# A change to a kernel

A Trainium2 kernel in Tile for eight cores. Each change is traced through the code before it is run; then its result is given, and at the end why.

## The inputs

From the reference program:

~~~python
kernel_name = 'mk_xattn_ffn_d1_seqx_r8_02cea0'
~~~

The reference program's inputs, by name, type and shape, before any split over the cores:

~~~text
x: bfloat16 [32, 56, 128]
ctx_1024: bfloat16 [32, 1500, 128]
L0_xattn_Wq: bfloat16 [128, 128]
L0_xattn_bq: bfloat16 [128]
L0_xattn_Wk: bfloat16 [128, 128]
L0_xattn_bk: bfloat16 [128]
L0_xattn_Wv: bfloat16 [128, 128]
L0_xattn_bv: bfloat16 [128]
L0_ffn_Wq: bfloat16 [16, 64, 128]
L0_ffn_Wk: bfloat16 [16, 64, 128]
L0_ffn_Wv: bfloat16 [8, 64, 128]
L0_ffn_Ws: bfloat16 [16, 8, 128]
L0_ffn_Wd: bfloat16 [16, 8, 128]
L0_ffn_Wo: bfloat16 [8, 128, 64]
~~~

## The kernel

This version passes the check below.

~~~python
import contextlib
import numpy as np
import ml_dtypes
import concourse.bass as bass
import concourse.tile as tile
from concourse import mybir
BF = mybir.dt.bfloat16
F32 = mybir.dt.float32
ACTF = mybir.ActivationFunctionType
OP = mybir.AluOpType
AX = mybir.AxisListType
B, T, C = 4, 56, 128
NK, KP, KT = 1500, 125, 12
H, DH, E = 16, 64, 8
HP = H // 2
G = 7
EPS = 1e-5
def input_shard_spec():
    ax = ("core_a", "core_b", "hbm")
    return {"x": (ax, None, None), "ctx_1024": (ax, None, None)}
def _constants():
    p = np.arange(128)
    ident = np.eye(128)
    dv = ((p[:, None] % 64) // 8 == np.arange(128)[None, :] // 16)
    dy = (p[:, None] // 16 == np.arange(64)[None, :] // 8)
    par = (p[:, None] // 64 == np.arange(2)[None, :])
    grp = (p[:, None] // 8 == np.arange(16)[None, :])
    t8 = (p[:, None] % 8 == np.arange(8)[None, :])
    return np.concatenate([ident, dv, dy, par, grp, t8], axis=1).astype(ml_dtypes.bfloat16)
NCST = 128 + 128 + 64 + 2 + 16 + 8
def kernel(tc: tile.TileContext, ins: dict, outs: list) -> None:
    nc = tc.nc
    out = outs[0]
    te, ve, se, gp = nc.tensor, nc.vector, nc.scalar, nc.gpsimd
    const_dram = nc.inline_tensor(_constants(), name="xffn_consts")
    with contextlib.ExitStack() as ctx:
        sb = ctx.enter_context(tc.tile_pool(name="sb", bufs=1))
        ps = ctx.enter_context(tc.tile_pool(name="ps", bufs=1, space=bass.MemoryType.PSUM))
        def sbt(shape, dt, name):
            return sb.tile(shape, dt, name=name, tag=name, bufs=1)
        def psT(p, shape, dt=F32):
            return ps.tile(shape, dt, name=f"psT{p}", tag=f"psT{p}", bufs=4)
        evac_n = [0]
        def evac(out_, in_):
            evac_n[0] += 1
            if evac_n[0] % 2:
                ve.tensor_copy(out_, in_)
            else:
                se.copy(out_, in_)
        xt = sbt([128, 2, C], BF, "xt")
        ve.memset(xt[:], 0.0)
        warm = sbt([128, 512], BF, "warm")
        ve.memset(warm[:], 0.0)
        cst = sbt([128, NCST], BF, "cst")
        ident = cst[:, 0:128]
        dv = cst[:, 128:256]
        dy = cst[:, 256:320]
        par2 = cst[:, 320:322]
        grp = cst[:, 322:338]
        t8m = cst[:, 338:346]
        wq = sbt([128, C], BF, "wq")
        wk = sbt([128, C], BF, "wk")
        wv = sbt([128, C], BF, "wv")
        bq = sbt([128, 1], BF, "bq")
        bvb = sbt([128, C], BF, "bvb")
        ctxs = [sbt([KP, KT, C], BF, f"ctx{b}") for b in range(B)]
        fq = sbt([128, 8, C], BF, "fq")
        fk = sbt([128, 8, C], BF, "fk")
        fv = sbt([128, 4, C], BF, "fv")
        fg = sbt([128, 2, C], BF, "fg")
        fo = sbt([128, E, DH], BF, "fo")
        def load_ctx(b):
            nc.sync.dma_start(out=ctxs[b][:], in_=ins["ctx_1024"][b].rearrange("(p t) c -> p t c", t=KT))
        xv = ins["x"].rearrange("(p s) t c -> s t p c", s=2)
        nc.sync.dma_start(out=wq[:], in_=ins["L0_xattn_Wq"][:])
        nc.sync.dma_start(out=wk[:], in_=ins["L0_xattn_Wk"][:])
        for s in range(2):
            nc.scalar.dma_start(out=xt[s * 64:s * 64 + T], in_=xv[s])
        nc.sync.dma_start(out=cst[:], in_=const_dram[:])
        nc.gpsimd.dma_start(out=bq[:], in_=ins["L0_xattn_bq"][:].unsqueeze(1))
        mhalf = sbt([128, 2], F32, "mhalf")
        gp.memset(mhalf[:], -0.5)
        for b in range(B):
            load_ctx(b)
        nc.gpsimd.dma_start(out=wv[:], in_=ins["L0_xattn_Wv"][:])
        nc.gpsimd.dma_start(out=bvb[:], in_=ins["L0_xattn_bv"][:].partition_broadcast(128))
        nc.sync.dma_start(out=fq[:], in_=ins["L0_ffn_Wq"].rearrange("(n a) d c -> (a d) n c", a=2))
        nc.sync.dma_start(out=fk[:], in_=ins["L0_ffn_Wk"].rearrange("(n a) d c -> (a d) n c", a=2))
        nc.sync.dma_start(out=fg[:, 0], in_=ins["L0_ffn_Ws"].rearrange("h e c -> (h e) c"))
        nc.sync.dma_start(out=fg[:, 1], in_=ins["L0_ffn_Wd"].rearrange("h e c -> (h e) c"))
        nc.sync.dma_start(out=fv[:], in_=ins["L0_ffn_Wv"].rearrange("(n a) d c -> (a d) n c", a=2))
        nc.sync.dma_start(out=fo[:], in_=ins["L0_ffn_Wo"].rearrange("e f d -> f e d"))
        for i in range(8):
            w_ps = psT(i % 2, [128, 512])
            te.matmul(w_ps[:], warm[:, :128], warm[:], start=True, stop=True)
        P_, FP, vT_, yT_ = [], [], [], []
        for p in range(2):
            t = sbt([128, KT, 128], BF, f"P{p}")
            gp.memset(t[:, :, KP:], 0.0)
            P_.append(t)
            t = sbt([128, H, 64], BF, f"FP{p}")
            gp.memset(t[:, :, T:], 0.0)
            FP.append(t)
            t = sbt([128, H, 64], BF, f"vT{p}")
            gp.memset(t[:, :, T:], 0.0)
            vT_.append(t)
            t = sbt([128, 4, 2, 64], BF, f"yT{p}")
            gp.memset(t[:, :, :, T:], 0.0)
            yT_.append(t)
        m_ps = psT(0, [128, C])
        te.matmul(m_ps[:], wq[:], wk[:], start=True, stop=True)
        m_sb = sbt([128, C], BF, "m_sb")
        se.copy(m_sb[:], m_ps[:])
        bqk_ps = psT(1, [128, 1])
        te.matmul(bqk_ps[:], wk[:], bq[:], start=True, stop=True)
        bqk = sbt([128, 1], F32, "bqk")
        se.copy(bqk[:], bqk_ps[:])
        xn = sbt([128, 2, C], BF, "xn")
        xnT = sbt([128, 2, 128], BF, "xnT")
        qp = sbt([128, 2, 128], BF, "qp")
        ag = sbt([128, 2, 2], F32, "ag_a")
        rs = sbt([128, 2], F32, "rs_a")
        for p in range(2):
            st = sbt([128, 6], F32, f"st_a{p}")
            ve.bn_stats(st[:], xt[:, p])
            ve.bn_aggr(ag[:, p], st[:])
        ve.tensor_scalar(rs[:], ag[:, :, 1], EPS, None, op0=OP.add)
        gp.tensor_tensor(out=rs[:], in0=rs[:], in1=mhalf[:], op=OP.pow)
        for p in range(2):
            ve.tensor_scalar(xn[:, p], xt[:, p], ag[:, p, 0:1], rs[:, p:p + 1], op0=OP.subtract, op1=OP.mult)
        t_ps = psT(0, [128, 2, 128], BF)
        for p in range(2):
            te.transpose(t_ps[:, p], xn[:, p], ident)
        ve.tensor_copy(xnT[:], t_ps[:])
        q_ps = psT(1, [128, 2, 128])
        te.matmul(q_ps[:], m_sb[:], xnT[:], start=True, stop=True)
        ve.tensor_scalar(qp[:], q_ps[:], bqk[:], None, op0=OP.add)
        wvT = sbt([128, 128], BF, "wvT")
        xb = sbt([128, 2, C], F32, "xb")
        x2 = sbt([128, 2, C], F32, "x2")
        res = sbt([128, 2, C], BF, "res")
        def prep_xattn():
            wvT_ps = psT(1, [128, 128], BF)
            te.transpose(wvT_ps[:], wv[:], ident)
            se.copy(wvT[:], wvT_ps[:])
            for p in range(2):
                gp.tensor_tensor(out=xb[:, p], in0=xt[:, p], in1=bvb[:], op=OP.add)
        def xattn(p):
            cT = [sbt([128, NK], BF, f"ctxT{2 * p + s}") for s in range(2)]
            for s in range(2):
                for half in range(2):
                    t_ps = psT(p, [128, 6, 128], BF)
                    for i in range(6):
                        te.transpose(t_ps[:, i, :KP], ctxs[2 * p + s][:, half * 6 + i], ident[:KP, :KP])
                    evac(cT[s][:, half * 750:half * 750 + 750].rearrange("c (t k) -> c t k", k=KP), t_ps[:, :, :KP])
                yield
            m3 = sbt([128, 3], F32, f"m3{p}")
            s_pss = []
            for n in range(3):
                s_ps = psT(p, [128, 4, KP])
                s_pss.append(s_ps)
                for s in range(2):
                    te.matmul(s_ps[s * 64:s * 64 + 64], qp[:, p, s * 64:s * 64 + 64],
                              cT[s][:, n * 500:(n + 1) * 500], start=True, stop=True)
                ve.tensor_reduce(m3[:, n:n + 1], s_ps[:], axis=AX.XY, op=OP.max)
            nm = sbt([128, 1], F32, f"nmA{p}")
            ve.tensor_reduce(nm[:], m3[:], axis=AX.X, op=OP.max, negate=True)
            yield
            P = P_[p]
            sm3 = sbt([128, 3], F32, f"sm3{p}")
            PT = sbt([128, KT, 128], BF, f"PT{p}")
            for n in range(3):
                se.activation(P[:, n * 4:n * 4 + 4, :KP], s_pss[n][:], ACTF.Exp, bias=nm[:], accum_out=sm3[:, n:n + 1])
                pt_ps = psT(p, [128, 4, 128], BF)
                for i in range(4):
                    te.transpose(pt_ps[:, i], P[:, n * 4 + i], ident)
                ve.tensor_copy(PT[:, n * 4:n * 4 + 4], pt_ps[:])
            yield
            o_ps = psT(p, [128, 2, 64])
            for s in range(2):
                for t in range(KT):
                    te.matmul(o_ps[:, s], ctxs[2 * p + s][:, t], PT[:KP, t, s * 64:s * 64 + 64],
                              start=(s == 0 and t == 0), stop=(t == KT - 1), skip_group_check=True)
            oT = sbt([128, 128], BF, f"oT{p}")
            se.copy(oT[:], o_ps[:].rearrange("c s t -> c (s t)"))
            sm = sbt([128, 1], F32, f"sm{p}")
            ve.tensor_reduce(sm[:], sm3[:], axis=AX.X, op=OP.add)
            ve.reciprocal(sm[:], sm[:])
            v_ps = psT(p, [128, C])
            te.matmul(v_ps[:], oT[:], wvT[:], start=True, stop=True)
            ve.scalar_tensor_tensor(out=x2[:, p], in0=v_ps[:], scalar=sm[:], in1=xb[:, p], op0=OP.mult, op1=OP.add)
            yield
        aT = sbt([128, H, C], BF, "aT")
        fvT = sbt([128, 4, 128], BF, "fvT")
        fvTe = fvT[:].rearrange("c n (a d) -> c (n a) d", a=2)
        fgT = sbt([128, 2, 128], BF, "fgT")
        foT = sbt([128, 4, 128], BF, "foT")
        def prep_ffn():
            t_ps = psT(1, [128, 2, 128], BF)
            for i in range(2):
                te.transpose(t_ps[:, i], fg[:, i], ident)
            ve.tensor_copy(fgT[:], t_ps[:])
            t_ps = psT(1, [128, 4, 128], BF)
            for i in range(4):
                te.transpose(t_ps[:, i], fv[:, i], ident)
            ve.tensor_scalar(fvT[:], t_ps[:], 0.5, None, op0=OP.mult)
            yield
            for n in range(2):
                a_ps = [psT(par, [128, 4, C]) for par in range(2)]
                for i in range(8):
                    h = n * 8 + i
                    r = slice((h % 2) * 64, (h % 2) * 64 + 64)
                    te.matmul(a_ps[h % 2][:, i // 2], fk[r, h // 2], fq[r, h // 2], start=True, stop=True)
                ve.tensor_scalar(aT[:, n * 8 + 1:n * 8 + 8:2], a_ps[1][:], DH ** -0.5, None, op0=OP.mult)
                se.mul(aT[:, n * 8:n * 8 + 8:2], a_ps[0][:], DH ** -0.5)
                yield
            t_ps = psT(1, [128, 4, 128], BF)
            for i in range(4):
                te.transpose(t_ps[:, i], fo[:, 2 * i:2 * i + 2].rearrange("f a d -> f (a d)"), ident)
            ve.tensor_copy(foT[:], t_ps[:])
            yield
        def ffn(p):
            xT = sbt([128, 2, 64], BF, f"xT{p}")
            x2n = sbt([128, C], BF, f"x2n{p}")
            st = sbt([128, 6], F32, f"st_f{p}")
            ag = sbt([128, 2], F32, f"ag_f{p}")
            rs = sbt([128, 1], F32, f"rs_f{p}")
            ve.bn_stats(st[:], x2[:, p])
            ve.bn_aggr(ag[:], st[:])
            ve.tensor_scalar(rs[:], ag[:, 1:2], EPS, None, op0=OP.add)
            gp.tensor_tensor(out=rs[:], in0=rs[:], in1=mhalf[:, :1], op=OP.pow)
            ve.tensor_scalar(x2n[:], x2[:, p], ag[:, 0:1], rs[:], op0=OP.subtract, op1=OP.mult)
            t_ps = psT(p, [128, 128], BF)
            te.transpose(t_ps[:], x2n[:], ident)
            ve.tensor_copy(xT[:].rearrange("c s t -> c (s t)"), t_ps[:])
            xTf = xT[:].rearrange("c s t -> c (s t)")
            xTc = xT[:, :, :T]
            yield
            g_ps = psT(p, [128, 2, H, E])
            te.matmul(g_ps[:].rearrange("t k h e -> t (k h e)"), xTf, fgT[:].rearrange("c k f -> c (k f)"), start=True, stop=True)
            g = sbt([128, 2, H, E], F32, f"g{p}")
            se.copy(g[:], g_ps[:])
            th = sbt([128, H, E], F32, f"th{p}")
            se.activation(th[:], g_ps[:, 0], ACTF.Tanh, scale=0.5)
            H2 = 2 * H
            gk = g[:].rearrange("t k h e -> t (k h) e")
            def tt(shape, a, b, op, nm):
                o = sbt(shape, F32, f"tt{nm}{p}")
                ve.tensor_tensor(out=o[:], in0=a, in1=b, op=op)
                return o
            hi = tt([128, H2, 4], gk[:, :, :4], gk[:, :, 4:], OP.max, "a")
            lo = tt([128, H2, 4], gk[:, :, :4], gk[:, :, 4:], OP.min, "b")
            h2 = tt([128, H2, 2], hi[:, :, :2], hi[:, :, 2:], OP.max, "c")
            c2 = tt([128, H2, 2], hi[:, :, :2], hi[:, :, 2:], OP.min, "d")
            l2 = tt([128, H2, 2], lo[:, :, :2], lo[:, :, 2:], OP.max, "e")
            l2b = tt([128, H2, 2], l2[:], c2[:], OP.max, "f")
            c1 = tt([128, H2, 1], h2[:, :, :1], h2[:, :, 1:], OP.min, "g")
            l1 = tt([128, H2, 1], l2b[:, :, :1], l2b[:, :, 1:], OP.max, "h")
            m2 = tt([128, H2, 1], l1[:], c1[:], OP.max, "i")
            sel = sbt([128, H2, E], BF, f"sel{p}")
            ve.tensor_tensor(out=sel[:], in0=gk, in1=m2[:].to_broadcast([128, H2, E]), op=OP.is_ge)
            mix = sbt([128, E, H], BF, f"mix{p}")
            ve.scalar_tensor_tensor(out=mix[:].rearrange("t e h -> t h e"), in0=th[:], scalar=1.0, in1=sel[:, :H], op0=OP.add, op1=OP.mult)
            mixR = sbt([128, 8, H], BF, f"mixR{p}")
            selR = sbt([128, 16, E], BF, f"selR{p}")
            mixD = nc.dram_tensor(f"mix_dram{p}", [128, E, H], BF)
            selD = nc.dram_tensor(f"sel_dram{p}", [128, H, E], BF)
            nc.sync.dma_start(out=mixD[:], in_=mix[:])
            nc.sync.dma_start(out=mixR[:], in_=mixD[:].rearrange("(a w) e h -> (w e) a h", w=16))
            nc.sync.dma_start(out=selD[:], in_=sel[:, H:])
            nc.sync.dma_start(out=selR[:], in_=selD[:].rearrange("(a t) h e -> (t h) a e", t=8))
            yield
            pr_ps = psT(p, [128, E, T])
            for e in range(E):
                for s in range(2):
                    te.matmul(pr_ps[s * 64:s * 64 + 64, e], fvTe[:, e], xTc[:, s], start=True, stop=True)
            prT = sbt([128, T, E], BF, f"prT{p}")
            ve.tensor_copy(prT[:].rearrange("k t e -> k e t"), pr_ps[:])
            wT = sbt([128, H, 2, T], BF, f"wT{p}")
            for n in range(4):
                w_ps = psT(p, [128, 4, 2, T])
                for i in range(4):
                    te.matmul(w_ps[:, i], aT[:, n * 4 + i], xTc, start=True, stop=True)
                if n == 1:
                    ve.tensor_copy(wT[:, n * 4:n * 4 + 4], w_ps[:])
                else:
                    se.copy(wT[:, n * 4:n * 4 + 4], w_ps[:])
            yield
            pe_ps = psT(p, [128, 4, 128], BF)
            for gi in range(4):
                nt = min(16, T - gi * 16)
                te.transpose(pe_ps[:nt * 8, gi], prT[:, gi * 16:gi * 16 + nt].rearrange("k t e -> k (t e)"), ident)
            pe = sbt([128, 4, 128], BF, f"pe{p}")
            ve.tensor_copy(pe[:, :3], pe_ps[:, :3])
            se.copy(pe[:64, 3], pe_ps[:64, 3])
            nm = sbt([128, H], BF, f"nmF{p}")
            s_pss = []
            for a in range(2):
                s_ps = psT(p, [128, 8, T])
                s_pss.append(s_ps)
                for s in range(2):
                    te.matmul(s_ps[s * 64:s * 64 + 64], xT[:, s], wT[:, a * 8:a * 8 + 8, s], start=True, stop=False, skip_group_check=True)
                with nc.allow_low_precision(reason="row max rounded to bf16"):
                    ve.tensor_reduce(nm[:, a * 8:a * 8 + 8], s_ps[:], axis=AX.X, op=OP.max, negate=True)
            yield
            for a in range(2):
                te.matmul(s_pss[a][:], ident, nm[:, a * 8:a * 8 + 8].unsqueeze(2).to_broadcast([128, 8, T]), start=False, stop=True,
                          skip_group_check=True)
                se.activation(FP[p][:, a * 8:a * 8 + 8, :T], s_pss[a][:], ACTF.Exp)
            PT = sbt([128, HP, 2, 64], BF, f"FPT{p}")
            for a in range(2):
                pt_ps = psT(p, [128, 4, 128], BF)
                for i in range(4):
                    te.transpose(pt_ps[:, i], FP[p][:, a * 8 + 2 * i:a * 8 + 2 * i + 2].rearrange("k h j -> k (h j)"), ident)
                ve.tensor_copy(PT[:, a * 4:a * 4 + 4].rearrange("k a s i -> k a (s i)"), pt_ps[:])
            yield
            mb = sbt([128, 8, 8, H], BF, f"mb{p}")
            ve.tensor_tensor(out=mb[:], in0=mixR[:].unsqueeze(2).to_broadcast([128, 8, 8, H]),
                             in1=dv.rearrange("p (t h) -> p t h", h=H).unsqueeze(1).to_broadcast([128, 8, 8, H]), op=OP.mult)
            vT_ps = [psT(p, [128, 4, 8, H]) for _ in range(2)]
            for gi in range(G):
                half = slice((gi % 2) * 64, (gi % 2) * 64 + 64)
                for s in range(2):
                    te.matmul(vT_ps[gi % 2][s * 64:s * 64 + 64, gi // 2], pe[half, gi // 2, s * 64:s * 64 + 64],
                              mb[half, s * 4 + gi // 2].rearrange("p t h -> p (t h)"), start=True, stop=True)
            vT = vT_[p]
            vTv = vT[:, :, :T].rearrange("k h (g t) -> k g t h", t=8)
            ve.tensor_copy(vTv[:, 0::2], vT_ps[0][:])
            se.copy(vTv[:, 1::2], vT_ps[1][:, :3])
            v = sbt([128, HP, 128], BF, f"v{p}")
            for a in range(2):
                v_ps = psT(p, [128, 4, 128], BF)
                for i in range(4):
                    hp = a * 4 + i
                    te.transpose(v_ps[:, i], vT[:, 2 * hp:2 * hp + 2].rearrange("k h t -> k (h t)"), ident)
                evac(v[:, a * 4:a * 4 + 4], v_ps[:])
            yield
            sm_ps = psT(p, [128, H])
            for hp in range(HP):
                te.matmul(sm_ps[:, 2 * hp:2 * hp + 2], PT[:, hp].rearrange("k s i -> k (s i)"), par2, start=True, stop=True)
            rF = sbt([128, H], F32, f"rF{p}")
            ve.reciprocal(rF[:], sm_ps[:])
            rL = sbt([128, 8, H], F32, f"rL{p}")
            gp.tensor_tensor(out=rL[:], in0=rF[:].unsqueeze(1).to_broadcast([128, 8, H]),
                             in1=t8m.unsqueeze(2).to_broadcast([128, 8, H]), op=OP.mult)
            rR_ps = psT(p, [128, 16])
            te.matmul(rR_ps[:], rL[:].rearrange("k t h -> k (t h)"), grpf[:], start=True, stop=True)
            selN = sbt([128, 16, E], BF, f"selN{p}")
            ve.tensor_tensor(out=selN[:], in0=selR[:], in1=rR_ps[:].unsqueeze(2).to_broadcast([128, 16, E]), op=OP.mult)
            yb = sbt([128, 16, 8, E], BF, f"yb{p}")
            ve.tensor_tensor(out=yb[:], in0=selN[:].unsqueeze(2).to_broadcast([128, 16, 8, E]),
                             in1=dy.rearrange("k (t e) -> k t e", e=E).unsqueeze(1).to_broadcast([128, 16, 8, E]), op=OP.mult)
            at = sbt([128, T, H], BF, f"at{p}")
            at_ps = [psT(p, [128, HP, T]) for _ in range(2)]
            for hp in range(HP):
                for s in range(2):
                    for u in range(2):
                        ru = slice(u * 64, u * 64 + 64)
                        te.matmul(at_ps[u][s * 64:s * 64 + 64, hp], v[ru, hp, s * 64:s * 64 + 64], PT[ru, hp, s, :T], start=True, stop=True)
            ve.tensor_copy(at[:, :, 0::2].rearrange("k i h -> k h i"), at_ps[0][:])
            se.copy(at[:, :, 1::2].rearrange("k i h -> k h i"), at_ps[1][:])
            yield
            an = sbt([128, G, 2, DH], BF, f"an{p}")
            for g0, g1 in ((0, 4), (4, 7)):
                an_ps = psT(p, [128, g1 - g0, 2, DH], BF)
                for gi in range(g0, g1):
                    te.transpose(an_ps[:, gi - g0].rearrange("k s d -> k (s d)"), at[:, gi * 8:gi * 8 + 8].rearrange("k i h -> k (i h)"), ident)
                evac(an[:, g0:g1], an_ps[:])
            y_ps = psT(p, [128, 2, G, 8, 4])
            for s in range(2):
                for gi in range(G):
                    for par in range(2):
                        te.matmul(y_ps[par * 64:par * 64 + 64, s, gi], an[:, gi, s], yb[:, s * 8 + gi, :, par::2], start=True, stop=True)
            yT = yT_[p]
            for s in range(2):
                evac(yT[:, :, s, :T].rearrange("k q (g t) -> k g t q", t=8), y_ps[:, s])
            r_ps = psT(p, [128, C])
            for q in range(4):
                te.matmul(r_ps[:], yT[:, q].rearrange("k s t -> k (s t)"), foT[:, q], start=(q == 0), stop=(q == 3))
            ve.tensor_tensor(out=res[:, p], in0=r_ps[:], in1=x2[:, p], op=OP.add)
            yield
        grpf = sbt([128, 16], F32, "grpf")
        gp.tensor_copy(grpf[:], grp)
        def run(*gens):
            live = list(gens)
            while live:
                for gen in list(live):
                    try:
                        next(gen)
                    except StopIteration:
                        live.remove(gen)
        prep_xattn()
        run(xattn(0), prep_ffn())
        run(xattn(1), ffn(0))
        run(ffn(1))
        every = sbt([128, 8, 2, C], BF, "every")
        with tc.collective(replica_groups=[list(range(8))], shared_outs=[every[:]], sems=1) as cc:
            (recv,) = cc.sems
            cc.remote_dma_broadcast_einops(every[:], res[:], remote_sem=recv, repeat="R p a f -> S p R a f")
            cc.wait_inc(recv, 16, acquire=[every[:]])
        ov = out.rearrange("(r p s) t f -> s t r p f", r=8, p=2)
        nc.sync.dma_start(out=ov[0], in_=every[0:T])
        nc.scalar.dma_start(out=ov[1], in_=every[64:64 + T])
~~~

## The check

Each version is built for the chip and then run in the instruction-level simulator with its race detector on. The run must end, and the outputs must be finite and agree with the reference within bounds. A version can fail by a data race, a semaphore race, a deadlock, NaN or inf, wrong values, a read of memory that it has not written, or a refusal by the build. The simulator fills memory that was never written with NaN and refuses most reads of bytes that still belong to an earlier tile. Tile gives a tile its slot at its first write; tiles of one tag take their slots in the order in which the code first writes them, while other ready work may be reordered; a deadlock over slots is found when the kernel is built.

## Change 1, to the kernel above

~~~diff
--- before.py
+++ after.py
@@ -73,17 +73,18 @@
             nc.sync.dma_start(out=ctxs[b][:], in_=ins["ctx_1024"][b].rearrange("(p t) c -> p t c", t=KT))
         xv = ins["x"].rearrange("(p s) t c -> s t p c", s=2)
         nc.sync.dma_start(out=wq[:], in_=ins["L0_xattn_Wq"][:])
-        nc.sync.dma_start(out=wk[:], in_=ins["L0_xattn_Wk"][:])
         for s in range(2):
             nc.scalar.dma_start(out=xt[s * 64:s * 64 + T], in_=xv[s])
         nc.sync.dma_start(out=cst[:], in_=const_dram[:])
+        load_ctx(0)
+        nc.sync.dma_start(out=wk[:], in_=ins["L0_xattn_Wk"][:])
         nc.gpsimd.dma_start(out=bq[:], in_=ins["L0_xattn_bq"][:].unsqueeze(1))
+        nc.gpsimd.dma_start(out=wv[:], in_=ins["L0_xattn_Wv"][:])
+        nc.gpsimd.dma_start(out=bvb[:], in_=ins["L0_xattn_bv"][:].partition_broadcast(128))
         mhalf = sbt([128, 2], F32, "mhalf")
         gp.memset(mhalf[:], -0.5)
-        for b in range(B):
+        for b in range(1, B):
             load_ctx(b)
-        nc.gpsimd.dma_start(out=wv[:], in_=ins["L0_xattn_Wv"][:])
-        nc.gpsimd.dma_start(out=bvb[:], in_=ins["L0_xattn_bv"][:].partition_broadcast(128))
         nc.sync.dma_start(out=fq[:], in_=ins["L0_ffn_Wq"].rearrange("(n a) d c -> (a d) n c", a=2))
         nc.sync.dma_start(out=fk[:], in_=ins["L0_ffn_Wk"].rearrange("(n a) d c -> (a d) n c", a=2))
         nc.sync.dma_start(out=fg[:, 0], in_=ins["L0_ffn_Ws"].rearrange("h e c -> (h e) c"))
@@ -124,8 +125,7 @@
             st = sbt([128, 6], F32, f"st_a{p}")
             ve.bn_stats(st[:], xt[:, p])
             ve.bn_aggr(ag[:, p], st[:])
-        ve.tensor_scalar(rs[:], ag[:, :, 1], EPS, None, op0=OP.add)
-        gp.tensor_tensor(out=rs[:], in0=rs[:], in1=mhalf[:], op=OP.pow)
+        rstd = gp.scalar_tensor_tensor(out=rs[:], in0=ag[:, :, 1], scalar=EPS, in1=mhalf[:], op0=OP.add, op1=OP.pow)
         for p in range(2):
             ve.tensor_scalar(xn[:, p], xt[:, p], ag[:, p, 0:1], rs[:, p:p + 1], op0=OP.subtract, op1=OP.mult)
         t_ps = psT(0, [128, 2, 128], BF)
@@ -135,6 +135,7 @@
         q_ps = psT(1, [128, 2, 128])
         te.matmul(q_ps[:], m_sb[:], xnT[:], start=True, stop=True)
         ve.tensor_scalar(qp[:], q_ps[:], bqk[:], None, op0=OP.add)
+        grpf = sbt([128, 16], F32, "grpf")
         wvT = sbt([128, 128], BF, "wvT")
         xb = sbt([128, 2, C], F32, "xb")
         x2 = sbt([128, 2, C], F32, "x2")
@@ -143,8 +144,10 @@
             wvT_ps = psT(1, [128, 128], BF)
             te.transpose(wvT_ps[:], wv[:], ident)
             se.copy(wvT[:], wvT_ps[:])
-            for p in range(2):
-                gp.tensor_tensor(out=xb[:, p], in0=xt[:, p], in1=bvb[:], op=OP.add)
+            with tc.issue_after(rstd):
+                gp.tensor_copy(grpf[:], grp)
+                for p in range(2):
+                    gp.tensor_tensor(out=xb[:, p], in0=xt[:, p], in1=bvb[:], op=OP.add)
         def xattn(p):
             cT = [sbt([128, NK], BF, f"ctxT{2 * p + s}") for s in range(2)]
             for s in range(2):
@@ -227,8 +230,7 @@
             rs = sbt([128, 1], F32, f"rs_f{p}")
             ve.bn_stats(st[:], x2[:, p])
             ve.bn_aggr(ag[:], st[:])
-            ve.tensor_scalar(rs[:], ag[:, 1:2], EPS, None, op0=OP.add)
-            gp.tensor_tensor(out=rs[:], in0=rs[:], in1=mhalf[:, :1], op=OP.pow)
+            gp.scalar_tensor_tensor(out=rs[:], in0=ag[:, 1:2], scalar=EPS, in1=mhalf[:, :1], op0=OP.add, op1=OP.pow)
             ve.tensor_scalar(x2n[:], x2[:, p], ag[:, 0:1], rs[:], op0=OP.subtract, op1=OP.mult)
             t_ps = psT(p, [128, 128], BF)
             te.transpose(t_ps[:], x2n[:], ident)
@@ -379,8 +381,6 @@
                 te.matmul(r_ps[:], yT[:, q].rearrange("k s t -> k (s t)"), foT[:, q], start=(q == 0), stop=(q == 3))
             ve.tensor_tensor(out=res[:, p], in0=r_ps[:], in1=x2[:, p], op=OP.add)
             yield
-        grpf = sbt([128, 16], F32, "grpf")
-        gp.tensor_copy(grpf[:], grp)
         def run(*gens):
             live = list(gens)
             while live:
~~~

### Trace

1. The diff, hunk by hunk.
 - Loads: `wk` moves behind `cst` and a new early `load_ctx(0)` on the sync queue. `wv` and `bvb` move up on the gpsimd queue, ahead of `mhalf`'s memset. The context loop becomes `range(1, B)`.
 - Attention norm: a DVE add and a Pool pow on `rs` [128, 2] fp32 become one `gp.scalar_tensor_tensor`, whose result is named `rstd`.
 - `grpf` [128, 16] fp32 (tag `grpf`) is created before `prep_xattn`.
 - `prep_xattn`: the `grpf` copy and both `xb` adds go inside `tc.issue_after(rstd)`.
 - FFN norm: the same fusion on `rs` [128, 1], twice in all (p = 0, 1).
 - The old `grpf` tile and copy before `run` are removed.
 - No PSUM tag, semaphore or collective line is touched.

2. Loads: is every tile still loaded once, and before its first read? `load_ctx(0)` plus b = 1, 2, 3 gives ctx0 to ctx3, one write each. `def load_ctx` stands above the call and `ctxs` was built before it. `wk` is read first by `te.matmul(m_ps[:], wq[:], wk[:], ...)`, far below its load. `wv` is read by the transpose in `prep_xattn`, and `bvb` by the `xb` add. `cst` is still loaded before every reader in program order.

3. Could the new order of DMAs let a reader see bytes too soon? The Trainium skill's DMA page says that DMAs on one queue are not ordered in completion and that only the full semaphore count shows that data has landed. The kernel claims no queue order: each load writes its own tile (bufs=1, unique tag), and Tile derives a wait for each reader from the tile accesses. Moving a load changes when the count arrives, not whether the reader waits for it. The two `xt` loads still follow `ve.memset(xt[:], 0.0)` as a tracked write after write.

4. The fused norm, attention side. Old: rs = ag[:, :, 1] + EPS, then rs = rs ** -0.5. New: `in0=ag[:, :, 1], scalar=EPS, in1=mhalf[:], op0=OP.add, op1=OP.pow`. The kernel's use for `x2` (`op0=OP.mult` with `scalar=sm`, then `op1=OP.add` with `in1=xb`) fixes the form as (in0 op0 scalar) op1 in1. So the new value is (var + EPS) ** (-0.5), the same operand order as the old pow. Shapes: in0 is [128, 2] with step 2 elements, in1 [128, 2], out [128, 2].

5. Are those bytes written? `ve.bn_aggr(ag[:, p], st[:])` for p = 0 and p = 1 writes ag[:, 0, 0:2] and ag[:, 1, 0:2]; column 1 of each is the variance. `mhalf` is set by `gp.memset(mhalf[:], -0.5)` above, whole [128, 2]. Rows 56 to 63 and 120 to 127 of `xt` are zeros from the memset, so their variance is 0 and (0 + 1e-5) ** -0.5 is about 316. This is finite, as before.

6. Operand legality on Pool. The skill bars GpSimd from PSUM; `ag`, `mhalf` and `rs` all come from `sbt`, in SBUF, and are fp32. Pool already runs `OP.pow` through `tensor_tensor` in the base. Is `scalar_tensor_tensor` with `add` then `pow` available on Pool? The Trainium skill does not say: it neither lists it nor forbids it. The operands break no stated rule, but this remains the one thing that the printed lines cannot settle fully.

7. Ordering around the fusion. DVE writes `ag`, Pool reads `ag` and writes `rs`, and DVE reads `rs` in the `xn` `tensor_scalar`. The DVE-to-Pool hand-off existed on `rs`; it is now on `ag`. The strided read ag[:, :, 1] overlaps the tile that both bn_aggr calls wrote, so Tile tracks it as RAW. The `mhalf` memset and this op each stay on a partition's own core, so the cross-core hazard that the skill describes for successive Pool instructions does not arise even before Tile's dependencies are counted.

8. `tc.issue_after(rstd)`: can its edges close a cycle? The block traces one copy and two adds, all on `gp`, the engine of `rstd`. The edges run rstd → copy, xb0, xb1. The ancestors of `rstd` are bn_aggr, bn_stats, the `xt` loads and the `mhalf` memset. None reads `grpf` or `xb`, and none takes a PSUM slot. The graph stays acyclic. `rstd` is assigned at kernel level before `prep_xattn()` is called, so the closure finds it, and it is traced earlier than the block.

9. Do the added edges delay a Pool op that something earlier needs? `xb` is first read at the end of `xattn(0)`, and `grpf` by the `rR_ps` matmul in `ffn`. Both are downstream of `rstd` anyway, through `xn` and `qp`. The old Pool memsets of `P_`, `FP`, `vT_` and `yT_` lie outside the block and gain no edge.

10. `grpf` naming: is it bound and written before use? The tile is created before `prep_xattn` is defined and written there by `gp.tensor_copy(grpf[:], grp)`; `prep_xattn()` runs before any `run(...)`. The `ffn` generators read the same enclosing variable. `grp` is still cst[:, 322:338], 16 columns against 16. The NoSync nature of the edge does not matter here, since the copy's real dependency on the `cst` load is tracked separately. One write, same bytes: the removal loses nothing.

11. The FFN fusion: in0 `ag[:, 1:2]` [128, 1], in1 `mhalf[:, :1]`, out `rs` [128, 1]. `ag` is the local `ag_f{p}` tile, filled by the `bn_aggr` just above for p = 0 and p = 1 alike. Local `rs` does not touch `rs_a`. The reader, `x2n`'s tensor_scalar, follows.

12. PSUM slots: first-write order on psT0 and psT1 is by code order. The diff moves no `psT` call or matmul; `wvT_ps` is still before `run`. Eight slots of one bank each, four per tag, hold as they did: during `xattn(0)` the three `s_ps` tiles on psT0 are released in turn by the Exp reads. The new Pool edges add no PSUM holder, because `wvT_ps` is released by `se.copy`, outside the block.

13. SBUF size: `grpf` only moves, `rs` tiles are unchanged, and no new tag appears, so the total is the same.

14. Weighing. No ordering, slot, shape or initialisation fault was found. The riskiest new access is Pool's read of ag[:, :, 1], closed by both `ve.bn_aggr(ag[:, p], st[:])` writes, which Tile tracks. The residual risk is a refusal of `scalar_tensor_tensor` with pow on Pool. The forecast is that the version passes.

Verdict before the run: it passes the check (chance of passing: 86 in 100).

### Result

The version was refused by the build.

~~~text
ValueError: I-190: Engine Pool is invalid for TensorScalarPtr instruction. Must be DVE. A scalar_tensor_tensor runs only on the Vector engine (DVE), and the compiler refuses the program. Use nc.vector.scalar_tensor_tensor
~~~

## Trying a fix

Step 6 left this open: a `scalar_tensor_tensor` runs only on the Vector engine, which rules out both fused norms on Pool. The add returns to `ve.tensor_scalar`, the pow to `gp.tensor_tensor`; on DVE, `rstd` would give the Pool block no edge. `rstd` also takes `.ins`, since `tc.issue_after` needs an instruction with a name, not the builder's wrapper.

~~~diff
--- before.py
+++ after.py
@@ -126,5 +126,6 @@
             ve.bn_stats(st[:], xt[:, p])
             ve.bn_aggr(ag[:, p], st[:])
-        rstd = gp.scalar_tensor_tensor(out=rs[:], in0=ag[:, :, 1], scalar=EPS, in1=mhalf[:], op0=OP.add, op1=OP.pow)
+        ve.tensor_scalar(rs[:], ag[:, :, 1], EPS, None, op0=OP.add)
+        rstd = gp.tensor_tensor(out=rs[:], in0=rs[:], in1=mhalf[:], op=OP.pow).ins
         for p in range(2):
             ve.tensor_scalar(xn[:, p], xt[:, p], ag[:, p, 0:1], rs[:, p:p + 1], op0=OP.subtract, op1=OP.mult)
@@ -231,5 +232,6 @@
             ve.bn_stats(st[:], x2[:, p])
             ve.bn_aggr(ag[:], st[:])
-            gp.scalar_tensor_tensor(out=rs[:], in0=ag[:, 1:2], scalar=EPS, in1=mhalf[:, :1], op0=OP.add, op1=OP.pow)
+            ve.tensor_scalar(rs[:], ag[:, 1:2], EPS, None, op0=OP.add)
+            gp.tensor_tensor(out=rs[:], in0=rs[:], in1=mhalf[:, :1], op=OP.pow)
             ve.tensor_scalar(x2n[:], x2[:, p], ag[:, 0:1], rs[:], op0=OP.subtract, op1=OP.mult)
             t_ps = psT(p, [128, 128], BF)
~~~

Both instruction forms ran in the passing kernel with these operands, so the refusal loses its cause at both places. The load order, the early `grpf` and the `issue_after` block stay. `rstd` still stands for a Pool instruction, now the pow, and none of its ancestors reads `grpf` or `xb`, so no cycle forms. No tile is added. The remaining risk is that `.ins` is not the form the block accepts, which no printed line shows. Chance of passing: 85 in 100.

The patched version passed the check.

The run confirms that both norms build as the split pair; it was not made on a chip. The patch cures the fault and gives up the fusion in both norms, keeping the load order, the early `grpf` and the `issue_after` block. "`tc.issue_after` needs an instruction with a name" rests on no printed line: the run shows that `.ins` is accepted, not that plain `rstd` is refused. No run tested the addition of `.ins` alone.

## Why change 1 failed

The deciding rule is the build's: a `scalar_tensor_tensor` is legal on the Vector engine only, whatever its shapes, dtypes or memory. Before the change, the add stood on `ve` as a `tensor_scalar` and the pow on Pool as a `tensor_tensor`, so neither norm used the refused instruction.

The message does not say which of the two calls was refused. The attention one comes first in the code and is the likely one; the one in `ffn` breaks the same rule.

On a chip. The build refuses this version, so no program exists and nothing reaches a chip.

The trace in hindsight. Step 6 reached the deciding question and left it open. Its one support, that Pool already runs `OP.pow` through `tensor_tensor`, does not carry over to another instruction. The printed kernel gave a hint: its existing `scalar_tensor_tensor` calls, for `x2` and `mix`, are all on `ve`, while its Pool arithmetic is `gp.tensor_tensor`, and the norm was split between the engines. That is a hint rather than a proof, but step 14 named the refusal as the residual risk and still forecast a pass.

Step 8 checked that `rstd` is bound and that its edges close no cycle, but not what kind of object `tc.issue_after` takes; the patched version hands it the `.ins` of the pow, and whether the bare result would also build was not shown. Step 3 says that each load writes its own tile, but `xt` and `fg` take two loads each, on disjoint bytes; this plays no part in the failure. Step 8's list of the ancestors of `rstd` leaves out `ve.memset(xt[:], 0.0)`, which reads neither `grpf` nor `xb`, so its conclusion stands.

To carry over. When a change moves or fuses work into a different instruction on Pool, check that this instruction exists on that engine: `scalar_tensor_tensor` builds only on the Vector engine, even where Pool accepts a `tensor_tensor` with the same ALU operation.
